# A change to a kernel

A Trainium2 kernel in raw Bass. Each change is traced through the code before it is run; then its result is given, and at the end why.

## The kernel

This version passes the check below. Parts that the changes do not touch are left out, as marked.

~~~python
from contextlib import ExitStack
import concourse.bass as bass
from concourse import mybir
from concourse.alu_op_type import AluOpType as ALU
ACT = mybir.ActivationFunctionType
AX = mybir.AxisListType
F32, F16, I32, U32 = mybir.dt.float32, mybir.dt.float16, mybir.dt.int32, mybir.dt.uint32
ds = bass.ds
P = 128
N, D = 3125, 256
T = 25
LAST = N - (T - 1) * P
NP = T * P
KT = D // P
# ... lines 15 to 17 left out
CH = 2 * ((P * C1 + T * (2 * P - 1)) // (2 * P))
TURNS = CH // 16
BATCH, BATCH2 = 14, 16
E2, C2 = 32768, 288
BASE, DIGITS = 15, 3
HEADS, DH, KR = 8, 32, 4
QN = HEADS * KR
QKVN = 2 * QN + D
FF = 1024
FM = FF // P
NE, FE = 4, 512
EM = FE // P
GH = 4
ROW2 = 2 * GH + GH * NE
SUMS = GH + GH * NE
PART = 5
PARTS_N = T // PART
GROUPS = T // 4
# ... lines 36 to 41 stand in the diff
LOADS = ["x", "src", "dst", "edge_weight", "L0_gnn_weight", "L0_gnn_gamma", "L0_gnn_beta", "L0_mix_ln1_g",
# ... lines 43 to 46 left out
class Chain:
# ... lines 48 to 53 left out
    def go(self, ins):
        ins.then_inc(self.sem, 1)
        self.n = self.n + 1
    def join(self):
        self.eng.wait_ge(self.sem, self.n)
    def apart(self, count, at_once, step):
# ... lines 60 to 74 left out
    first = max(0, min(STEPS, at - COLUMNS_AT))
# ... lines 76 to 105 left out
def build(nc, A, out):
    with ExitStack() as ctx:
        def sb(name, shape, dt=F32):
            return ctx.enter_context(nc.sbuf_tensor(name, shape, dt))
        def sem(name):
            return ctx.enter_context(nc.semaphore(name))
        X = sb("X", [P, T, D])
        XN = sb("XN", [P, T, D])
        RQ = sb("RQ", [P, 8208])
        RR = sb("RR", [P, 11232])
        RT = sb("RT", [P, 6400])
        def cut(region, start, *shape):
            size = 1
            for s in shape:
                size *= s
            v = region[:, start:start + size]
            if len(shape) == 2:
                return v.rearrange("p (a b) -> p a b", a=shape[0])
            if len(shape) == 3:
                return v.rearrange("p (a b c) -> p a b c", a=shape[0], b=shape[1])
            return v
# ... lines 127 to 135 left out
        BD = cut(RQ, at, KT, QKVN); at += KT * QKVN
        bxb = cut(RQ, at, KT, P); at += KT * P
        SRC = cut(RQ, at, C1).bitcast(I32); at += C1
        DST = cut(RQ, at, C1).bitcast(I32); at += C1
        WT = cut(RQ, at, C1)
# ... lines 141 to 148 stand in the diff
        SRC2I = cut(RR, 5000, C2).bitcast(I32)
# ... lines 150 to 170 stand in the diff
        lhs = [cut(RT, 5376 + P * s, P).bitcast(F16) for s in range(RING)]
        rhs = [cut(RR, 10240 + C2 // 2 * s, C2 // 2).bitcast(F16) for s in range(RING)]
        ROWS = [cut(RT, D * s, D) for s in range(16)]
        SW = [cut(RT, 4096 + P * r, P) for r in range(8)]
        H2T = [cut(RT, 1280 + 1024 * b, KT, 512) for b in range(2)]
# ... lines 176 to 181 stand in the diff
        rowid = sb("rowid", [P, 1])
        ident = sb("ident", [P, P])
        tri = sb("tri", [P, P])
        low = sb("low", [P, P])
        ones = sb("ones", [P, P])
# ... lines 187 to 199 left out
        eb2 = sb("eb2", [NE, D])
# ... lines 201 to 204 left out
        RS = sb("RS", [P, 2048])
        REC = cut(RS, 0, CH + 16, 4)
# ... lines 207 to 213 stand in the diff
        K0, K1, K2 = sb("K0", [P, CH]), sb("K1", [P, CH]), sb("K2", [P, CH])
        K16 = sb("K16", [P, C1], F16)
        KI = sb("KI", [P, C2], I32)
        POSI = sb("POSI", [P, CH], I32)
        VAL = sb("VAL", [P, C2])
        DST_OFF, SRC_OFF = VAL[:, :], KI[:, :].bitcast(F32)
        cnts = sb("cnts", [P, 6, 64])
# ... lines 221 to 227 stand in the diff
        rank = sb("rank", [P, T, NE])
# ... lines 229 to 232 left out
        Y = [y_of(RR, 1600, 4), y_of(RR, 1600 + NE * 4 * D, 4), y_of(RQ, 0, 4), y_of(RQ, NE * 4 * D, 4),
             y_of(xn_flat, 0, 4), y_of(RT, 0, 4), y_of(RT, NE * 4 * D, 1)]
        B = [ctx.enter_context(nc.psum_tensor(f"bank{i}", [P, 512], F32)) for i in range(8)]
# ... lines 236 to 241 stand in the diff
         vec_step, stats_ready, root_ready, cnt_ready, pre_ready, pos1_ready, wxt_ready, wxt_out, wc_ready,
         wc_out, hh_ready, xr_ready, tp_done, t_out, proj_done, proj_out, sup_ready, mlp_in, recs_back,
         kmax_in, kmax_out, exp_go, exp_done, kv_done, kv_out, qc_ready, qt_done, qt_out, at_done, at_out,
# ... lines 245 to 251 stand in the diff
                "vec_step stats_ready root_ready cnt_ready pre_ready pos1_ready wxt_ready wxt_out wc_ready "
                "wc_out hh_ready xr_ready tp_done t_out proj_done proj_out sup_ready mlp_in recs_back "
                "kmax_in kmax_out exp_go exp_done kv_done kv_out qc_ready qt_done qt_out at_done at_out "
# ... lines 255 to 261 stand in the diff
        y_in = [sem(f"y_in{g}") for g in range(GROUPS + 1)]
# ... lines 263 to 269 stand in the diff
                   (bxc[:, :], col(A["L0_mix_bx"], KT)), (fb1[:, :], col(A["L0_mix_b1"], FM)),
# ... lines 271 to 293 left out
        def load_y(eng, g):
            tiles = 4 if g < GROUPS else 1
            for e in range(NE):
                eng.dma_start(Y[g][:, e, :, :], y_dram[e, g * 512:g * 512 + tiles * P, :].rearrange(
                    "(t p) d -> p t d", p=P)).then_inc(y_in[g], 16)
        block = ctx.enter_context(nc.Block())
        @block.sync
        def _(sp):
# ... lines 302 to 307 left out
            for name, tile in (("src", SRC), ("dst", DST), ("edge_weight", WT)):
# ... lines 309 to 316 left out
            p0, c0 = NP // C2, NP % C2
            head = C2 - c0
            full = (E2 - head) // C2
            rest = E2 - head - full * C2
            for r, tile in ((0, SRC2I), (1, DST2I)):
                e = A["L0_ffn_edge_index"][r:r + 1, :]
                sp.dma_start(tile[p0:p0 + 1, c0:C2], e[:, 0:head]).then_inc(edges2_in, 16)
                sp.dma_start(tile[p0 + 1:p0 + 1 + full, :],
                             e[:, head:head + full * C2].rearrange("a (p c) -> (a p) c", c=C2)).then_inc(edges2_in, 16)
                sp.dma_start(tile[p0 + 1 + full:p0 + 2 + full, 0:rest], e[:, E2 - rest:E2]).then_inc(edges2_in, 16)
            def store(t, b):
# ... lines 328 to 333 stand in the diff
                sp.wait_ge(scattered[h], 16 * C1 // 2)
# ... lines 335 to 340 stand in the diff
            sp.wait_ge(tab2_ready, 1)
            sp.dma_start(table2.rearrange("(t p) f -> p t f", p=P), HT).then_inc(tab2_out, 16)
            with sp.Fori(0, GROUPS) as g:
                for e in range(NE):
                    for h in range(2):
                        sp.wait_ge(eo_out, g * 8 + (2 + 2 * e + h + 1))
                        sp.dma_start(y_dram[e, ds((4 * g + 2 * h) * P, 2 * P), :].rearrange("(t p) d -> p t d", p=P),
                                     y_ring[(2 * e + h) % 4].rearrange("p (t d) -> p t d", t=2)).then_inc(y_out[(2 * e + h) % 4], 16)
            for e in range(NE):
                sp.wait_ge(eo_out, 2 + 8 * GROUPS + e + 1)
# ... lines 351 to 365 stand in the diff
            gp.memset(RT[:, 0:CH * 4], 0.0).then_inc(padded, 1)
# ... lines 367 to 369 left out
            gp.memset(X[:, T - 1, :], 0.0).then_inc(padded, 1)
# ... lines 371 to 374 left out
            gp.iota(iota_f[:, :], pattern=[[1, P]], base=0, channel_multiplier=0,
                    allow_small_or_imprecise_dtypes=True).then_inc(consts, 1)
            gp.iota(rowid[:, :], pattern=[[0, 1]], base=0, channel_multiplier=1,
                    allow_small_or_imprecise_dtypes=True).then_inc(consts, 1)
            gp.iota(jrow, pattern=[[2 * P, CH // 2]], base=0, channel_multiplier=0,
                    allow_small_or_imprecise_dtypes=True).then_inc(consts, 1)
# ... lines 381 to 393 stand in the diff
            gp.wait_ge(recs_zeroed, 16)
            at_index = lambda tile, c: bass.IndirectOffsetOnAxis(ap=tile[:, c:c + 1].bitcast(U32), axis=0)
# ... lines 396 to 404 left out
            for j in range(CH):
                if j >= 16:
                    gp.wait_ge(seg_done, j - 15)
# ... lines 408 to 430 stand in the diff
            act.sem_inc(qt_out, 2)
# ... lines 432 to 518 left out
            def gelus(g, e, tiles):
                act.wait_ge(eo_done, (8 * g + 2 * e + 2) if tiles == 4 or e < 2 else 8 * GROUPS + 3 + e)
                for m in range(EM):
                    act.wait_ge(ep_done, 2 + 16 * g + 4 * e + m + 1)
                    act.activation(EHID[e % 2][:, m, 0:P * tiles], B[2 + m % 2][:, 0:P * tiles], ACT.Gelu,
                                   bias=eb1[:, e, m:m + 1], scale=1.0).then_inc(ehid_out, 1)
            def emit(g, e, tiles):
                for h in range(2 if tiles == 4 else 1):
                    n, place, b = (2 * e + h, (2 * e + h) % 4, h) if tiles == 4 else (e, e, e % 2)
                    width = 2 * D if tiles == 4 else D
# ... lines 529 to 562 stand in the diff
# ... lines 563 to 567 left out
# ... lines 568 to 574 stand in the diff
            pe.sem_inc(eo_done, 4)
            pe.wait_ge(consts, N_CONSTS)
            def prefix(k, keys):
                pe.wait_ge(cnt_ready, k)
                mm(B[7][:, 0:keys], tri[:, :], cnts[:, 0, 0:keys], start=True, stop=True)
                mm(B[7][:, 64:64 + keys], ones[:, :], cnts[:, 0, 0:keys], start=True, stop=True).then_inc(pre_ready, 1)
            prefix(1, T)
            pe.wait_ge(weights_in, 16 * len(weights))
            for k in range(KT):
                for m in range(KT):
                    last = tr(B[k][:, P * m:P * m + P], Wx[:, m, P * k:P * k + P], ident[:, :])
# ... lines 586 to 591 left out
            for k in range(KT):
                last = mm(B[4][:, 0:QKVN], bxb[:, k, :], BD[:, k, :], start=(k == 0), stop=(k == KT - 1))
            last.then_inc(wc_ready, 1)
            pe.wait_ge(wc_out, 3)
            def turn(t, b):
# ... lines 597 to 599 left out
                for k in range(4):
                    last = tr(B[b][:, P * k:P * k + P], ring_n[b][:, P * k:P * k + P], ident[:, :])
# ... lines 602 to 690 left out
            for t in range(T):
                last = mm(B[4][:, 0:D], ones[:, :], AG[:, t, :], start=(t == 0), stop=(t == T - 1))
            last.then_inc(bn_done, 1)
            for t in range(T):
# ... lines 695 to 697 left out
                last = mm(B[5][:, 0:D], ones[0:n, :], SQ[0:n, t, :], start=(t == 0), stop=(t == T - 1))
            last.then_inc(bn_done, 1)
            def turn3(t, b):
                pe.wait_ge(n3_ready, t + 1)
                pe.wait_ge(t3_out, 2 * t + 2)
                for k in range(KT):
                    last = tr(B[b][:, P * k:P * k + P], ring_n[b][:, P * k:P * k + P], ident[:, :])
                last.then_inc(tp3_done, 1)
            def project3(t, b):
                pe.wait_ge(t3_out, 4 + 2 * t + 2)
                pe.wait_ge(h_out, t + 1)
                for k in range(KT):
                    last = mm(B[2 + b][:, 0:GH * NE], ring_t[b][:, k, :], Wg[:, k, :], start=(k == 0), stop=(k == KT - 1))
                last.then_inc(h_done, 1)
# ... lines 712 to 743 stand in the diff
                    n, b = (2 * e + h, h) if tiles == 4 else (e, e % 2)
                    pe.wait_ge(eo_out, 8 * g + n + 1)
                    for j in range(2 if tiles == 4 else 1):
                        for k in range(EM):
# ... lines 748 to 788 stand in the diff
            v = Chain(ve, vec_step)
            ts, tt, stt, cp = ve.tensor_scalar, ve.tensor_tensor, ve.scalar_tensor_tensor, ve.tensor_copy
            red, scan = ve.tensor_reduce, ve.tensor_tensor_scan
            ve.sem_inc(proj_out, 2)
            ve.sem_inc(at_out, 2)
# ... lines 794 to 800 stand in the diff
            ve.wait_ge(padded, 7)
            ts(SRC2I, flat_i[:, :], NP - 1, None, ALU.min).then_inc(padded2, 1)
            ts(DST2I, flat_i[:, :], NP - 1, None, ALU.min).then_inc(padded2, 1)
# ... lines 804 to 1110 left out
                    moved(n)
# ... lines 1112 to 1117 stand in the diff
            first_, goes_on = (FLG[:, i, :] for i in range(2))
# ... lines 1119 to 1146 left out
            small_w = lambda i: attn_w[:, i, :].unsqueeze(1).to_broadcast([P, T, GH * NE])
            by_head = lambda a: a.rearrange("p t (h e) -> p t h e", e=NE)
            for i in range(2):
# ... lines 1150 to 1183 stand in the diff
            v(cp(total, B[7][:, 64:64 + T]))
            v(scan(upto, total, total, 0.0, ALU.add, ALU.max))
            v(tt(end, upto, total, ALU.subtract))
            v(tt(end, end, count, ALU.add))
            v(tt(end, end, B[7][:, 0:T], ALU.add))
# ... lines 1189 to 1254 stand in the diff
            v(ve.reciprocal(small[:, 0:T * GH], small[:, 0:T * GH]))
            inv = small[:, 0:T * GH].rearrange("p (t h) -> p t h", t=T)
            v(tt(by_head(nodes2), by_head(msg), inv.unsqueeze(3).to_broadcast([P, T, GH, NE]), ALU.mult))
# ... lines 1258 to 1283 left out
            tt(gates[:, :, :], gates[:, :, :], gstat[:, :, 0:1].to_broadcast([P, T, NE]), ALU.subtract).then_inc(gate_go, 1)
            ve.wait_ge(gate_done, 1)
            v(tt(gates[:, :, :], rank[:, :, :], nodes3[:, :, 4:8], ALU.mult))
            v(red(gstat[:, :, 0], gates[:, :, :], AX.X, ALU.add))
            v(cp(small[:, 0:T], gstat[:, :, 0]))
# ... lines 1289 to 1305 stand in the diff
def kernel(**inputs):
# ... lines 1307 to 1319 left out
~~~

## The check

Each version is built for the chip and then run in the instruction-level simulator with its race detector on. The run must end, and the outputs must be finite and agree with the reference within bounds. A version can fail by a data race, a semaphore race, a deadlock, NaN or inf, wrong values, a read of memory that it has not written, or a refusal by the build. The simulator fills memory that was never written with NaN and refuses most reads of bytes that still belong to an earlier tile.

## Change 1, to the kernel above

~~~diff
--- before.py
+++ after.py
@@ -36,6 +36,8 @@
 RING, LEAD = 6, 6
 PASS_AT, PREFIX_AT, COLUMNS_AT, STEPS = (None, 0, 216), 10, 32, 176
 BUNCH = 8
+PIECES = ((0, 48), (48, 96), (96, 144), (144, 192), (192, 240), (240, 272), (272, 288))
+ORDER = (2, 3, 4, 0, 1, 5, 6)
 HC = C2 // GROUPS
 BIG = 1.0e30
 ROUND = 12582912.0
@@ -141,8 +143,8 @@
         QKV = cut(RQ, 0, T, QKVN)
         AG = XN[:, :, :]
         X2T = XN[:, :, :].rearrange("p t d -> p (t d)").rearrange("p (k n) -> p k n", k=KT)
-        of_place = [cut(RT, 5376 + 64 * s, 64).bitcast(F16) for s in range(8)]
-        of_tile = [cut(RT, 5888 + 16 * s, 16).bitcast(F16)[:, 0:T] for s in range(8)]
+        of_place = [cut(RT, 4992 + 512 * s, 512).bitcast(F16).rearrange("p (k c) -> p k c", c=BUNCH) for s in range(2)]
+        of_tile = [cut(RT, 6016 + 100 * s, 100).bitcast(F16).rearrange("p (k c) -> p k c", c=BUNCH) for s in range(2)]
         EW1 = cut(RQ, 0, NE, KT * FE).rearrange("p e (k n) -> p e k n", k=KT)
         EW2 = cut(RQ, NE * KT * FE, NE, EM * D).rearrange("p e (k n) -> p e k n", k=EM)
         counts = RR[:, 0:C1 * T // 2].bitcast(F16)
@@ -150,21 +152,28 @@
         DST2I = cut(RR, 5300, C2).bitcast(I32)
         jrow = cut(RR, 5600, CH // 2)
         W1s = cut(RR, 0, KT, FF)
-        bunches = [cut(RR, 6400 + 512 * i, 512).bitcast(F16).rearrange("p (k c) -> p k c", c=BUNCH) for i in range(5)]
+        bunches = [cut(RR, 6912 + 512 * i, 512).bitcast(F16).rearrange("p (k c) -> p k c", c=BUNCH) for i in range(5)]
         which, of_edge, of_chunk = bunches[0], bunches[1:3], bunches[3:5]
         of_dst, of_src = ([cut(RR, start + 512 * i, 512).bitcast(F16).rearrange("p (k c) -> p k c", c=BUNCH)
                            for i in range(2)] for start in (4096, 5120))
-        dst16, src16 = (cut(RR, 9328 + C2 // 2 * i, C2 // 2).bitcast(F16) for i in range(2))
-        place16 = cut(RR, 8960, C2 // 2).bitcast(F16)
-        lo16 = cut(RR, 8960 + C2 // 2, CH // 2).bitcast(F16)
+        dst16, src16 = (cut(RR, 9836 + C2 // 2 * i, C2 // 2).bitcast(F16) for i in range(2))
+        place16 = cut(RR, 9472, C2 // 2).bitcast(F16)
+        lo16 = cut(RR, 9616, CH // 2).bitcast(F16)
         HID = [cut(RR, 2048 + 4096 * b, FM, 512) for b in range(2)]
         SQ = cut(RR, 0, T, D)
         G = cut(RR, 0, C2, ROW2)
-        MF, MB, AD = (cut(RR, C2 * (ROW2 + GH * i), C2, GH) for i in range(3))
+        tile16 = cut(RR, 9472, C2 // 2).bitcast(F16)
+        own, ad, esc = (cut(RR, 7424 + 192 * i, 48, GH) for i in range(3))
+        drop = cut(RR, 8000, 48, 2 * GH)
+        crow = cut(RR, 9816, ROW2)
+        carried = cut(RR, 9840, T, ROW2)
+        head = cut(RR, 10944, ROW2)
+        blank = cut(RR, 6400, T + 1, ROW2)
         FLG = cut(RR, C2 * (ROW2 + 3 * GH), 2, C2)
         nodes = cut(RR, 0, T, ROW2)
         nodes2 = cut(RR, T * ROW2, T, GH * NE)
         nodes3 = cut(RR, T * (ROW2 + GH * NE), T, GH * NE)
+        nexp = cut(RR, T * (ROW2 + 2 * GH * NE), T, 2 * GH)
         tmp_s = RT[:, 0:13 * C1]
         stat = cut(RT, 0, 3, D)
         ring_s = [cut(RT, 768 + D * b, D) for b in range(2)]
@@ -176,6 +185,7 @@
         W2s = cut(RT, 3328, FM, D)
         EHID = [cut(RT, 16 * ROW2 + 2048 * b, EM, 512) for b in range(2)]
         crows = cut(RT, 16 * ROW2 + 4096, GH, P)
+        weight = cut(RT, 4992, GH, P)
         iota = sb("iota", [P, 512], F16)
         iota_f = sb("iota_f", [P, P])
         flat_i = sb("flat_i", [P, C2], I32)
@@ -207,7 +217,7 @@
         diag = [cut(xn_flat, NE * 4 * D + 8 * P * b, 2, 4 * P).rearrange("p e (t n) -> p e t n", t=4) for b in range(2)]
         gT = [RS[0:NE, 512 * b:512 * b + 512] for b in range(2)]
         M2 = cut(RS, 0, P)
-        MADD = [cut(RS, P * (1 + i), P) for i in range(2)]
+        MADD = cut(RS, P, P)
         DG = cut(RS, 3 * P, GH, P)
         HT = cut(RS, 7 * P, T, ROW2)
         DG2 = cut(RS, 7 * P + T * ROW2, GH, P)
@@ -221,7 +231,8 @@
         blk_i = sb("blk_i", [P, CH // 2], I32)
         DSTS = sb("DSTS", [P, C2])
         SRCSI = sb("SRCSI", [P, C2], I32)
-        dedge = sb("dedge", [P, 1])
+        dedge, nedge = sb("dedge", [P, 1]), sb("nedge", [P, 1])
+        headi, corri = sb("headi", [P, 1], I32), sb("corri", [P, 1], I32)
         endi = sb("endi", [P, T], I32)
         small = sb("small", [P, 256])
         gates = sb("gates", [P, T, NE])
@@ -236,6 +247,7 @@
         table1 = nc.dram_tensor("table1", [NP, D], F32, kind="Internal").ap()
         recs = nc.dram_tensor("recs", [P * CH, 4], F32, kind="Internal").ap()
         table2 = nc.dram_tensor("table2", [NP, ROW2], F32, kind="Internal").ap()
+        corr = nc.dram_tensor("corr", [NP + P, ROW2], F32, kind="Internal").ap()
         sums2 = nc.dram_tensor("sums2", [P * C2, ROW2], F32, kind="Internal").ap()
         y_dram = nc.dram_tensor("y_dram", [NE, NP, D], F32, kind="Internal").ap()
         (consts, padded, padded2, x_in, edges1_in, edges2_in, recs_zeroed, bd_zeroed, weights_in, signs,
@@ -245,7 +257,7 @@
          n2_ready, tp2_done, t2_out, hp_done, hid_out, op_done, fx_added, bias_added, op_added, perm_ready, perm_used, place_ready, pick_ready, hist_ready, hist_used,
          sorted2_ready, edge_in, idx2_ready, ends_ready, chunks_ready, sw_ready, seg_done,
          seg_added, bn_go, bn_done, act_bn, experts_in, n3_ready, tp3_done, t3_out, h_done, h_out,
-         tab2_ready, tab2_out, carry_go, carry_done, esc_go, esc_done, sums_ready, sums_out,
+         tab2_ready, tab2_out, carry_go, carry_done, esc_go, esc_done, sums_ready, sums_out, head_in, corr_blank, corr_zeroed, corr_ready, corr_out, corr_in, node_go, node_done,
          nodes_in, gate_go, gate_done, ep_done, ehid_out, eo_done, eo_out, gates_ready, gt_done, gt_out, diag_ready, gb_done, gb_added, combined, out_done) = (
             sem(n) for n in (
                 "consts padded padded2 x_in edges1_in edges2_in recs_zeroed bd_zeroed weights_in signs "
@@ -255,7 +267,7 @@
                 "n2_ready tp2_done t2_out hp_done hid_out op_done fx_added bias_added op_added perm_ready perm_used place_ready pick_ready hist_ready hist_used "
                 "sorted2_ready edge_in idx2_ready ends_ready chunks_ready sw_ready seg_done "
                 "seg_added bn_go bn_done act_bn experts_in n3_ready tp3_done t3_out h_done h_out "
-                "tab2_ready tab2_out carry_go carry_done esc_go esc_done sums_ready sums_out "
+                "tab2_ready tab2_out carry_go carry_done esc_go esc_done sums_ready sums_out head_in corr_blank corr_zeroed corr_ready corr_out corr_in node_go node_done "
                 "nodes_in gate_go gate_done ep_done ehid_out eo_done eo_out gates_ready gt_done gt_out diag_ready gb_done gb_added combined out_done").split())
         sup_out = [sem(f"sup_out{b}") for b in range(2)]
         y_out = [sem(f"y_out{i}") for i in range(4)]
@@ -263,7 +275,7 @@
         scattered = [sem(f"scattered{h}") for h in range(2)]
         slot = [sem(f"slot{i}") for i in range(16)]
         rows2_in = [sem(f"rows2_in{h}") for h in range(2)]
-        N_CONSTS = 10
+        N_CONSTS = 11
         col = lambda v, k: v.rearrange("(k p) -> p k", k=k)
         weights = [(g1[:, :], col(A["L0_mix_ln1_g"], KT)), (b1[:, :], col(A["L0_mix_ln1_b"], KT)),
                    (g2[:, :], col(A["L0_mix_ln2_g"], KT)), (b2[:, :], col(A["L0_mix_ln2_b"], KT)),
@@ -328,6 +340,9 @@
                 sp.wait_ge(sup_ready, t + 1)
                 sp.dma_start(table1[ds(t * P, P), :], ring_s[b]).then_inc(sup_out[b], 16)
             tiles_in_pairs(sp, store)
+            sp.wait_ge(corr_blank, 2)
+            sp.dma_start(corr.rearrange("(p t) f -> p (t f)", p=P), blank.rearrange("p t f -> p (t f)")).then_inc(corr_zeroed, 16)
+            sp.wait_ge(corr_zeroed, 16)
             sp.dma_start(W1s, A["L0_mix_W1"].rearrange("(k p) n -> p k n", p=P)).then_inc(mlp_in, 16)
             sp.dma_start(W2s, A["L0_mix_W2"].rearrange("(k p) n -> p k n", p=P)).then_inc(mlp_in, 16)
             for h in range(2):
@@ -335,6 +350,7 @@
             sp.dma_start(REC[:, 0:CH, :], recs.rearrange("(p c) f -> p c f", p=P)).then_inc(recs_back, 16)
             sp.wait_ge(sorted2_ready, 1)
             sp.dma_start(dedge[1:P, 0:1], DSTS[0:P - 1, C2 - 1:C2]).then_inc(edge_in, 16)
+            sp.dma_start(nedge[0:P - 1, 0:1], DSTS[1:P, 0:1]).then_inc(edge_in, 16)
             sp.wait_ge(seg_added, 4 + CH // 2)
             sp.dma_start(EW1, A["L0_ffn_W1"].rearrange("e (k p) n -> p e k n", p=P)).then_inc(experts_in, 16)
             sp.dma_start(EW2, A["L0_ffn_W2"].rearrange("e (k p) n -> p e k n", p=P)).then_inc(experts_in, 16)
@@ -351,15 +367,21 @@
                 sp.dma_start(y_dram[e, (T - 1) * P:NP, :], y_ring[e][:, 0:D]).then_inc(y_out[e], 16)
             for s in range(4):
                 sp.wait_ge(y_out[s], 16 + 16 * (2 * GROUPS + 1))
-            sp.wait_ge(sums_out, 16)
-            for g in range(2, GROUPS + 1):
+            for g in (2, 3, 4):
                 load_y(sp, g)
-            for g in range(GROUPS):
-                sp.wait_ge(combined, g + 1)
-                sp.dma_start(out[g * 512:(g + 1) * 512, :].rearrange("(t p) d -> p t d", p=P),
-                             X[:, 4 * g:4 * g + 4, :]).then_inc(out_done, 16)
-            sp.wait_ge(combined, GROUPS + 1)
-            sp.dma_start(out[(T - 1) * P:N, :], X[0:LAST, T - 1, :]).then_inc(out_done, 16)
+            sp.wait_ge(sums_out, 16 * len(PIECES))
+            load_y(sp, 0)
+            sp.wait_ge(corr_out, 16)
+            sp.dma_start(carried, corr[0:NP, :].rearrange("(t p) f -> p t f", p=P)).then_inc(corr_in, 16)
+            for g in (1, 5, 6):
+                load_y(sp, g)
+            for i, g in enumerate(ORDER):
+                sp.wait_ge(combined, i + 1)
+                if g < GROUPS:
+                    sp.dma_start(out[g * 512:(g + 1) * 512, :].rearrange("(t p) d -> p t d", p=P),
+                                 X[:, 4 * g:4 * g + 4, :]).then_inc(out_done, 16)
+                else:
+                    sp.dma_start(out[(T - 1) * P:N, :], X[0:LAST, T - 1, :]).then_inc(out_done, 16)
             sp.wait_ge(out_done, 16 * (GROUPS + 1))
         @block.gpsimd
         def _(gp):
@@ -381,13 +403,17 @@
             gp.memset(ones[:, :], 1.0).then_inc(consts, 1)
             gp.memset(epsc[:, :], EPS).then_inc(consts, 1)
             gp.memset(dedge[:, :], -1.0).then_inc(consts, 1)
+            gp.memset(nedge[:, :], -1.0).then_inc(consts, 1)
             gp.memset(BD, 0.0).then_inc(bd_zeroed, 1)
+            gp.memset(blank, 0.0).then_inc(corr_blank, 1)
+            gp.wait_ge(corr_blank, 1)
+            gp.memset(blank[:, :, 0:GH], -BIG).then_inc(corr_blank, 1)
             gp.memset(hmask[:, :], 1.0).then_inc(consts, 1)
-            gp.wait_ge(consts, 8)
+            gp.wait_ge(consts, 9)
             hm = hmask[:, :].rearrange("p (h d) -> p h d", h=HEADS)
             gp.affine_select(out=hm, in_=hm, compare_op=ALU.is_ge, fill=0.0, base=0,
                              pattern=[[-KR, HEADS], [0, DH]], channel_multiplier=1).then_inc(consts, 1)
-            gp.wait_ge(consts, 9)
+            gp.wait_ge(consts, 10)
             gp.affine_select(out=hm, in_=hm, compare_op=ALU.is_ge, fill=0.0, base=KR - 1,
                              pattern=[[KR, HEADS], [0, DH]], channel_multiplier=-1).then_inc(consts, 1)
             gp.wait_ge(pos1_ready, 1)
@@ -408,23 +434,19 @@
                 gp.indirect_dma_start(ROWS[j % 16], None, table1, at_index(POSI, j)).then_inc(slot[j % 16], 16)
             gp.wait_ge(tab2_out, 16)
             gp.wait_ge(idx2_ready, 1)
+            gp.indirect_dma_start(head, None, table2, at_index(headi, 0)).then_inc(head_in, 16)
             for c in range(C2):
                 h, turn = c // BATCH2 % 2, c // (2 * BATCH2)
                 if c % BATCH2 == 0 and turn:
                     gp.wait_ge(rows2_in[h], 16 * BATCH2 * turn)
                 gp.indirect_dma_start(G[:, c, :], None, table2, at_index(SRCSI, c)).then_inc(rows2_in[h], 16)
-            gp.wait_ge(sums_ready, 1)
-            gp.dma_start(sums2.rearrange("(p c) f -> p c f", p=P), G).then_inc(sums_out, 16)
-            gp.wait_ge(sums_out, 16)
+            gp.wait_ge(sums_out, 16 * len(PIECES))
             gp.wait_ge(ends_ready, 1)
             for t in range(T):
-                gp.indirect_dma_start(
-                    nodes[:, t, :], None, sums2,
-                    bass.IndirectOffsetOnAxis(ap=endi[:, t:t + 1].bitcast(U32), axis=0)).then_inc(nodes_in, 16)
-            for s in range(4):
-                gp.wait_ge(y_out[s], 16 + 16 * 4)
-            for g in range(2):
-                load_y(gp, g)
+                if t == 16:
+                    gp.wait_ge(corr_ready, 1)
+                    gp.indirect_dma_start(corr, at_index(corri, 0), crow, None).then_inc(corr_out, 16)
+                gp.indirect_dma_start(nodes[:, t, :], None, sums2, at_index(endi, t)).then_inc(nodes_in, 16)
         @block.scalar
         def _(act):
             act.sem_inc(t_out, 6)
@@ -529,34 +551,52 @@
                     act.wait_ge(eo_done, 4 + 8 * g + n + 1)
                     act.wait_ge(y_out[place], 16 + 32 * g + (16 * (e // 2) if tiles == 4 else 0))
                     act.activation(y_ring[place][:, 0:width], B[4 + b][:, 0:width], ACT.Copy).then_inc(eo_out, 1)
-            def moe(g, tiles):
+            def moe(g, tiles, between=None):
                 gelus(g, 0, tiles)
                 for e in range(NE):
                     if e + 1 < NE:
                         gelus(g, e + 1, tiles)
                     emit(g, e, tiles)
-            with act.Fori(0, GROUPS) as g:
+                    if between and e == 1:
+                        between()
+            def piece_out(k):
+                first, last = PIECES[k]
+                act.wait_ge(sums_ready, k + 1)
+                act.dma_start(sums2.rearrange("(p c) f -> p c f", p=P)[:, first:last, :], G[:, first:last, :]).then_inc(sums_out, 16)
+            def piece(k):
+                act.wait_ge(esc_go, k + 1)
+                width = PIECES[k][1] - PIECES[k][0]
+                act.activation(drop[:, 0:width, :], drop[:, 0:width, :], ACT.Exp).then_inc(esc_done, 1)
+                if k:
+                    piece_out(k - 1)
+            moe(0, 4)
+            for g in range(1, GROUPS - 1):
                 moe(g, 4)
+                piece(g - 1)
+            moe(GROUPS - 1, 4, lambda: piece(GROUPS - 2))
             moe(GROUPS, 1)
-            act.wait_ge(esc_go, 1)
-            act.activation(G[:, :, GH:2 * GH], MF, ACT.Exp).then_inc(esc_done, 1)
+            piece(GROUPS - 1)
+            piece(GROUPS)
+            piece_out(GROUPS)
+            act.wait_ge(carry_go, 4)
+            act.activation(weight, weight, ACT.Exp, scale=-1.0).then_inc(esc_done, 1)
+            act.wait_ge(node_go, 1)
+            act.activation(nexp, nexp, ACT.Exp).then_inc(node_done, 1)
             root(5, gstat[:, :, 1], gstat[:, :, 1])
             act.wait_ge(gate_go, 1)
             act.activation(rank[:, :, :], gates[:, :, :], ACT.Exp).then_inc(gate_done, 1)
             act.wait_ge(gates_ready, 1)
-            for g in range(GROUPS + 1):
+            for i, g in enumerate(ORDER):
                 width = 4 * P if g < GROUPS else P
-                act.wait_ge(gt_done, g + 1)
-                if g >= 2:
-                    act.wait_ge(gb_done, g - 1)
-                act.activation(gT[g % 2][:, 0:width], B[g % 2][0:NE, 0:width], ACT.Copy).then_inc(gt_out, 1)
-                if g == 0:
+                act.wait_ge(gt_done, i + 1)
+                if i >= 2:
+                    act.wait_ge(gb_done, i - 1)
+                act.activation(gT[i % 2][:, 0:width], B[i % 2][0:NE, 0:width], ACT.Copy).then_inc(gt_out, 1)
+                if i == 0:
                     act.wait_ge(eo_done, 4 + 8 * GROUPS + NE)
-                for j in range(4 if g < GROUPS else 1):
-                    for e in range(2):
-                        last = act.activation(diag[g % 2][:, e, j, :], ident[:, :], ACT.Copy,
-                                              scale=gates[:, 4 * g + j, 2 + e:3 + e])
-                    last.then_inc(diag_ready, 1)
+                for j in range(0, 4 if g < GROUPS else 1, 2):
+                    act.activation(diag[i % 2][:, 0, j, :], ident[:, :], ACT.Copy,
+                                   scale=gates[:, 4 * g + j, 3:4]).then_inc(diag_ready, 1)
         @block.tensor
         def _(pe):
             mm, tr = nc.tensor.matmul, nc.tensor.transpose
@@ -568,7 +608,6 @@
             pe.sem_inc(hp_done, 16)
             pe.sem_inc(op_done, 8)
             pe.sem_inc(perm_used, RING)
-            pe.sem_inc(hist_used, 8)
             pe.sem_inc(tp3_done, 2)
             pe.sem_inc(h_done, 2)
             pe.sem_inc(ep_done, 2)
@@ -712,32 +751,23 @@
             tiles_ahead(pe, turn3, project3)
             pe.wait_ge(carry_go, 1)
             mm(B[6][:, 0:2 * P], ones[:, :], DG[:, 0:2, :].rearrange("p a b -> p (a b)"), start=True, stop=True).then_inc(carry_done, 1)
-            def carry_scores():
-                pe.wait_ge(carry_go, 2)
-                mm(B[1][:, 0:GH], M2, small[:, 0:GH], start=True, stop=True)
-                mm(B[6][:, :], ones[:, :], DG.rearrange("p a b -> p (a b)"), start=True, stop=True).then_inc(carry_done, 1)
-                pe.wait_ge(carry_go, 3)
-                mm(B[7][:, :], ones[:, :], DG2.rearrange("p a b -> p (a b)"), start=True, stop=True).then_inc(carry_done, 1)
-            def carry_sums():
-                pe.wait_ge(carry_go, 4)
-                mm(B[1][:, 32:32 + SUMS], M2, small[:, 32:32 + SUMS], start=True, stop=True).then_inc(carry_done, 1)
             pe.wait_ge(experts_in, 32)
-            def histogram(g, some):
-                known = isinstance(g, int)
+            def histogram(some):
                 for j in some:
-                    pe.wait_ge(hist_ready, g * HC + j + 1)
-                    mm(B[0][:, 0:T], of_place[j % 8], of_tile[j % 8], start=(known and g == 0 and j == 0),
-                       stop=(known and g == GROUPS - 1 and j == HC - 1), skip_group_check=True).then_inc(hist_used, 1)
-            def first(g, e, tiles):
+                    b = j // BUNCH
+                    pe.wait_ge(hist_ready, b + 1)
+                    mm(B[0][:, 0:T], of_place[b % 2][:, :, j % BUNCH], of_tile[b % 2][:, :, j % BUNCH], start=(j == 0),
+                       stop=(j == C2 - 1), skip_group_check=True).then_inc(hist_used, 1)
+            def first(g, e, tiles, counting):
                 n = P * tiles
                 for m in range(EM):
                     pe.wait_ge(ehid_out, 16 * g + 4 * e + m + 1)
                     for k in range(KT):
                         last = mm(B[2 + m % 2][:, 0:n], EW1[:, e, k, P * m:P * m + P],
-                                  X2T[:, k, ds(g * 512, n)], start=(k == 0), stop=(k == KT - 1))
+                                  X2T[:, k, g * 512:g * 512 + n], start=(k == 0), stop=(k == KT - 1))
                     last.then_inc(ep_done, 1)
-                    if tiles == 4:
-                        histogram(g, range(12 * e + 3 * m, 12 * e + 3 * m + 3))
+                    if counting:
+                        histogram(range(72 * e + 18 * m, 72 * e + 18 * m + 18))
             def second(g, e, tiles):
                 pe.wait_ge(ehid_out, 2 + 16 * g + 4 * e + 4)
                 for h in range(2 if tiles == 4 else 1):
@@ -748,41 +778,49 @@
                             last = mm(B[4 + b][:, D * j:D * j + D], EHID[e % 2][:, k, P * (2 * h + j):P * (2 * h + j) + P],
                                       EW2[:, e, k, :], start=(k == 0), stop=(k == EM - 1))
                     last.then_inc(eo_done, 1)
-            def moe(g, tiles):
-                first(g, 0, tiles)
+            def moe(g, tiles, counting=False):
+                first(g, 0, tiles, counting)
                 for e in range(NE):
                     if e + 1 < NE:
-                        first(g, e + 1, tiles)
+                        first(g, e + 1, tiles, counting)
                     second(g, e, tiles)
-            moe(0, 4)
-            with pe.Fori(1, GROUPS - 1) as g:
+            moe(0, 4, counting=True)
+            prefix(5, T)
+            for g in range(1, GROUPS):
                 moe(g, 4)
-            moe(GROUPS - 1, 4)
-            prefix(5, T)
             moe(GROUPS, 1)
-            carry_scores()
-            carry_sums()
+            pe.wait_ge(carry_go, 2)
+            mm(B[6][:, :], ones[:, :], DG.rearrange("p a b -> p (a b)"), start=True, stop=True).then_inc(carry_done, 1)
+            pe.wait_ge(carry_go, 3)
+            mm(B[7][:, :], ones[:, :], DG2.rearrange("p a b -> p (a b)"), start=True, stop=True).then_inc(carry_done, 1)
+            pe.wait_ge(carry_go, 5)
+            for h in range(GH):
+                last = mm(B[1][:, 5 * h:5 * h + 5], weight[:, h, :], small[:, 32 + 5 * h:37 + 5 * h], start=True, stop=True)
+            last.then_inc(carry_done, 1)
             pe.wait_ge(gates_ready, 1)
-            def turn_gates(g):
-                if g >= 2:
-                    pe.wait_ge(gt_out, g - 1)
+            def turn_gates(i):
+                g = ORDER[i]
+                if i >= 2:
+                    pe.wait_ge(gt_out, i - 1)
                 for j in range(4 if g < GROUPS else 1):
-                    last = tr(B[g % 2][0:NE, P * j:P * j + P], gates[:, 4 * g + j, :], ident[:, :])
+                    last = tr(B[i % 2][0:NE, P * j:P * j + P], gates[:, 4 * g + j, :], ident[:, :])
                 last.then_inc(gt_done, 1)
             turn_gates(0)
-            for g in range(GROUPS + 1):
-                if g < GROUPS:
-                    turn_gates(g + 1)
-                pe.wait_ge(gt_out, g + 1)
-                if g >= 2:
-                    pe.wait_ge(gb_added, g - 1)
+            diags = 0
+            for i, g in enumerate(ORDER):
+                if i < GROUPS:
+                    turn_gates(i + 1)
+                pe.wait_ge(gt_out, i + 1)
+                if i >= 2:
+                    pe.wait_ge(gb_added, i - 1)
                 pe.wait_ge(y_in[g], 16 * NE)
                 for j in range(4 if g < GROUPS else 1):
-                    pe.wait_ge(diag_ready, 4 * g + j + 1)
-                    o = B[2 + 2 * (g % 2) + j // 2][:, D * (j % 2):D * (j % 2) + D]
-                    mm(o, gT[g % 2][:, P * j:P * j + P], eb2[:, :], start=True, stop=False)
-                    mm(o, diag[g % 2][:, 0, j, :], Y[g][:, 2, j, :], start=False, stop=False)
-                    last = mm(o, diag[g % 2][:, 1, j, :], Y[g][:, 3, j, :], start=False, stop=True)
+                    o = B[2 + 2 * (i % 2) + j // 2][:, D * (j % 2):D * (j % 2) + D]
+                    last = mm(o, gT[i % 2][:, P * j:P * j + P], eb2[:, :], start=True, stop=(j % 2 == 1))
+                    if j % 2 == 0:
+                        diags = diags + 1
+                        pe.wait_ge(diag_ready, diags)
+                        last = mm(o, diag[i % 2][:, 0, j, :], Y[g][:, 3, j, :], start=False, stop=True)
                 last.then_inc(gb_done, 1)
         @block.vector
         def _(ve):
@@ -794,7 +832,7 @@
             ve.sem_inc(op_added, 2)
             ve.sem_inc(seg_added, 4)
             ve.sem_inc(h_out, 2)
-            ve.wait_ge(consts, 10)
+            ve.wait_ge(consts, N_CONSTS)
             v(ts(ident[:, :], iota_f[:, :], rowid[:, 0:1], None, ALU.is_equal))
             v(ts(tri[:, :], iota_f[:, :], rowid[:, 0:1], None, ALU.is_gt))
             v(ts(low[:, :], iota_f[:, :], rowid[:, 0:1], None, ALU.is_lt))
@@ -1112,6 +1150,7 @@
             add(CH // 2 - 1, at_block[(CH // 2 - 1) % 8])
             moved(2)
             v(ts(SRCSI[:, :], SRC_OFF, 2048.0, None, ALU.add))
+            v(cp(headi[:, :], DSTS[:, 0:1]))
             ve.sem_inc(idx2_ready, 1)
             ve.sem_inc(sorted2_ready, 1)
             ve.wait_ge(seg_added, 4 + CH // 2)
@@ -1150,34 +1189,39 @@
                 v(tt(nodes2, HT[:, :, 2 * GH:ROW2], small_w(i), ALU.mult))
                 v(red(HT[:, :, GH * i:GH * i + GH], by_head(nodes2), AX.X, ALU.add))
             ve.sem_inc(tab2_ready, 1)
-            ve.wait_ge(edge_in, 16)
+            ve.wait_ge(edge_in, 32)
             v(tt(first_[:, 1:C2], DSTS[:, 1:C2], DSTS[:, 0:C2 - 1], ALU.not_equal))
-            v(tt(first_[:, 0:1], DSTS[:, 0:1], dedge[:, 0:1], ALU.not_equal))
+            v(ve.memset(first_[:, 0:1], 0.0))
             v(ts(goes_on, first_, -1.0, 1.0, ALU.mult, ALU.add))
-            v(ve.memset(goes_on[:, 0:1], 1.0))
             v(ts(DG[:, 0, :], ident[:, :], DSTS[:, 0:1], None, ALU.mult))
             ts(DG[:, 1, :], ident[:, :], DSTS[:, C2 - 1:C2], None, ALU.mult).then_inc(carry_go, 1)
             ve.wait_ge(carry_done, 1)
             v(stt(M2, B[6][:, 0:P], DSTS[:, C2 - 1:C2], tri[:, :], ALU.is_equal, ALU.mult))
-            v(stt(MADD[0], B[6][:, P:2 * P], DSTS[:, 0:1], low[:, :], ALU.is_equal, ALU.mult))
-            v(ts(MADD[0], MADD[0], BIG, BIG, ALU.mult, ALU.subtract))
-            v(ts(MADD[1], M2, BIG, BIG, ALU.mult, ALU.subtract))
+            v(stt(MADD, B[6][:, P:2 * P], DSTS[:, 0:1], low[:, :], ALU.is_equal, ALU.mult))
+            v(ts(MADD, MADD, BIG, BIG, ALU.mult, ALU.subtract))
             bar = K2[:, 0:C2]
-            bar_back = K1[:, 0:C2]
-            held = K0[:, 0:C2]
             v(ts(bar, goes_on, BIG, BIG, ALU.mult, ALU.subtract))
-            v(ve.memset(bar_back[:, C2 - 1:C2], 0.0))
-            v(cp(bar_back[:, 0:C2 - 1], bar[:, 1:C2]))
-            v(ts(held, first_, -1.0, 1.0, ALU.mult, ALU.add))
-            v(scan(held, held, held, 1.0, ALU.mult, ALU.mult))
-            tile, lo = VAL[:, :], KI[:, :].bitcast(F32)
+            crosses, apart, spare = (small[:, 8 + i:9 + i] for i in range(3))
+            v(tt(crosses, DSTS[:, 0:1], dedge[:, :], ALU.is_equal))
+            v(tt(apart, DSTS[:, 0:1], nedge[:, :], ALU.not_equal))
+            v(tt(crosses, crosses, apart, ALU.mult))
+            v(ts(spare, rowid[:, :], float(NP), None, ALU.add))
+            v(tt(apart, DSTS[:, 0:1], spare, ALU.subtract))
+            v(tt(crosses, crosses, apart, ALU.mult))
+            v(tt(spare, spare, crosses, ALU.add))
+            v(cp(corri[:, :], spare))
+            tile = VAL[:, :]
             floor_div(tile, DSTS[:, :], P)
-            v(stt(lo, tile, -float(P), DSTS[:, :], ALU.mult, ALU.add))
-            for j in range(C2):
-                ve.wait_ge(hist_used, j + 1)
-                ts(of_place[j % 8], iota[:, 0:P], lo[:, j:j + 1], None, ALU.is_equal)
-                ts(of_tile[j % 8], iota[:, 0:T], tile[:, j:j + 1], None, ALU.is_equal).then_inc(hist_ready, 1)
-            ve.wait_ge(hist_used, 8 + C2)
+            v(stt(K16[:, 0:C2], tile, -float(P), DSTS[:, :], ALU.mult, ALU.add))
+            v(cp(tile16, tile))
+            for b in range(C2 // BUNCH):
+                if b >= 2:
+                    ve.wait_ge(hist_used, BUNCH * (b - 1))
+                some = slice(BUNCH * b, BUNCH * b + BUNCH)
+                tt(of_place[b % 2], which, K16[:, some].unsqueeze(1).to_broadcast([P, P, BUNCH]), ALU.is_equal)
+                tt(of_tile[b % 2], which[:, 0:T, :], tile16[:, some].unsqueeze(1).to_broadcast([P, T, BUNCH]),
+                   ALU.is_equal).then_inc(hist_ready, 1)
+            ve.wait_ge(hist_used, C2)
             count, total, upto, end = (cnts[:, i, 0:T] for i in range(4))
             cp(count, B[0][:, 0:T]).then_inc(cnt_ready, 1)
             ve.wait_ge(pre_ready, 5)
@@ -1189,66 +1233,83 @@
             v(ts(end, end, -1.0, None, ALU.add))
             v(cp(endi[:, :], end))
             ve.sem_inc(ends_ready, 1)
-            for h in range(2):
-                ve.wait_ge(rows2_in[h], 16 * C2 // 2)
-            def largest(k, into, src, barrier):
+            peak = lambda c: G[:, c, 0:GH]
+            ve.wait_ge(head_in, 16)
+            for k, (c0, c1) in enumerate(PIECES):
+                w = c1 - c0
+                here = slice(c0, c1)
+                for h in range(2):
+                    ve.wait_ge(rows2_in[h], 16 * BATCH2 * ((c1 // BATCH2 + 1 - h) // 2))
+                if k:
+                    v(cp(small[:, 4:8], ad[:, c0 - PIECES[k - 1][0] - 1, :]))
+                else:
+                    v(cp(small[:, 4:8], head[:, GH:2 * GH]))
+                v(tt(own[:, 0:w, :], G[:, here, GH:2 * GH], first_[:, here].unsqueeze(2).to_broadcast([P, w, GH]), ALU.mult))
                 for h in range(GH):
-                    v.go(scan(into(h), barrier, src(h), (-BIG if k is None else small[:, k + h:k + h + 1]), ALU.add, ALU.max))
+                    v.go(scan(ad[:, 0:w, h], goes_on[:, here], own[:, 0:w, h], small[:, 4 + h:5 + h], ALU.mult, ALU.add))
                 v.join()
+                v(tt(own[:, 0:w, :], G[:, here, 0:GH], ad[:, 0:w, :], ALU.add))
+                v(stt(esc[:, 0:w, :], own[:, 0:w, :], 0.2, own[:, 0:w, :], ALU.mult, ALU.max))
+                for h in range(GH):
+                    v.go(scan(G[:, here, h], bar[:, here], esc[:, 0:w, h], (G[:, c0 - 1, h:h + 1] if k else -BIG), ALU.add, ALU.max))
+                v.join()
+                some_bar = bar[:, here].unsqueeze(2).to_broadcast([P, w, GH])
+                if k:
+                    v(tt(drop[:, 0:w, 0:GH], G[:, c0 - 1:c1 - 1, 0:GH], some_bar, ALU.add))
+                else:
+                    v(ve.memset(drop[:, 0:1, 0:GH], -BIG))
+                    v(tt(drop[:, 1:w, 0:GH], G[:, c0:c1 - 1, 0:GH], bar[:, c0 + 1:c1].unsqueeze(2).to_broadcast([P, w - 1, GH]), ALU.add))
+                v(tt(drop[:, 0:w, 0:GH], drop[:, 0:w, 0:GH], G[:, here, 0:GH], ALU.subtract))
+                tt(drop[:, 0:w, GH:2 * GH], esc[:, 0:w, :], G[:, here, 0:GH], ALU.subtract).then_inc(esc_go, 1)
+                ve.wait_ge(esc_done, k + 1)
+                share = drop[:, 0:w, GH:2 * GH]
+                v.go(cp(G[:, here, GH:2 * GH], share))
+                m = G[:, here, 2 * GH:ROW2].rearrange("p c (h e) -> p c h e", e=NE)
+                v(tt(m, m, share.unsqueeze(3).to_broadcast([P, w, GH, NE]), ALU.mult))
+                for h in range(GH):
+                    for f in [GH + h] + [2 * GH + NE * h + e for e in range(NE)]:
+                        v.go(scan(G[:, here, f], drop[:, 0:w, h], G[:, here, f], (G[:, c0 - 1, f:f + 1] if k else 0.0), ALU.mult, ALU.add))
+                v.join()
+                ve.sem_inc(sums_ready, 1)
             def edge_rows(diag, edge):
                 for h in range(GH):
                     v.go(ts(diag[:, h, :], ident[:, :], edge[:, h:h + 1], None, ALU.mult))
                 v.join()
                 ve.sem_inc(carry_go, 1)
-            def carried_in(n):
-                v(tt(crows, B[6 + n][:, :].rearrange("p (h q) -> p h q", h=GH),
-                     MADD[n].unsqueeze(1).to_broadcast([P, GH, P]), ALU.add))
-                v(red(small[:, 16 + 4 * n:20 + 4 * n], crows, AX.X, ALU.max))
-            v(tt(MB, G[:, :, GH:2 * GH], first_.unsqueeze(2).to_broadcast([P, C2, GH]), ALU.mult))
+            by_five = lambda a: a.rearrange("p (h f) -> p h f", f=NE + 1)
+            v(cp(small[:, 0:GH], G[:, C2 - 1, 0:GH]))
+            edge_rows(DG, small[:, 0:GH])
+            v.go(cp(by_five(small[:, 32:32 + SUMS])[:, :, 0:1], G[:, C2 - 1, GH:2 * GH].unsqueeze(2)))
+            v(cp(by_five(small[:, 32:32 + SUMS])[:, :, 1:NE + 1], G[:, C2 - 1, 2 * GH:ROW2].rearrange("p (h e) -> p h e", e=NE)))
+            ve.wait_ge(carry_done, 2)
+            v(tt(crows, B[6][:, :].rearrange("p (h q) -> p h q", h=GH), MADD.unsqueeze(1).to_broadcast([P, GH, P]), ALU.add))
+            v(red(crow[:, 0:GH], crows, AX.X, ALU.max))
+            edge_rows(DG2, crow[:, 0:GH])
+            ve.wait_ge(carry_done, 3)
             for h in range(GH):
-                v.go(scan(AD[:, :, h], goes_on, MB[:, :, h], 0.0, ALU.mult, ALU.add))
+                v.go(ts(weight[:, h, :], B[7][:, P * h:P * h + P], small[:, h:h + 1], 0.0, ALU.subtract, ALU.max))
             v.join()
-            v(cp(small[:, 0:GH], AD[:, C2 - 1, :]))
-            fwd = (lambda h: MF[:, :, h], lambda h: G[:, :, h], bar)
-            back = (lambda h: MB[:, ::-1, h], lambda h: G[:, ::-1, h], bar_back[:, ::-1])
-            largest(None, *fwd)
-            edge_rows(DG, MF[:, C2 - 1, :])
-            largest(None, *back)
-            edge_rows(DG2, MB[:, 0, :])
-            ve.wait_ge(carry_done, 2)
-            v(cp(small[:, 8:8 + GH], B[1][:, 0:GH]))
-            for h in range(GH):
-                v.go(stt(AD[:, :, h], held, small[:, 8 + h:9 + h], AD[:, :, h], ALU.mult, ALU.add))
+            ve.sem_inc(carry_go, 1)
+            ve.wait_ge(esc_done, len(PIECES) + 1)
+            tt(weight, weight, M2.unsqueeze(1).to_broadcast([P, GH, P]), ALU.mult).then_inc(carry_go, 1)
+            ve.wait_ge(carry_done, 4)
+            v.go(cp(crow[:, GH:2 * GH].unsqueeze(2), by_five(B[1][:, 0:SUMS])[:, :, 0:1]))
+            v(cp(crow[:, 2 * GH:ROW2].rearrange("p (h e) -> p h e", e=NE), by_five(B[1][:, 0:SUMS])[:, :, 1:NE + 1]))
+            ve.sem_inc(corr_ready, 1)
+            ve.wait_ge(corr_in, 16)
+            ve.wait_ge(nodes_in, 16 * T)
+            most = nodes3[:, :, 0:GH]
+            v(tt(most, nodes[:, :, 0:GH], carried[:, :, 0:GH], ALU.max))
+            v.go(tt(nexp[:, :, 0:GH], nodes[:, :, 0:GH], most, ALU.subtract))
+            v(tt(nexp[:, :, GH:2 * GH], carried[:, :, 0:GH], most, ALU.subtract))
+            ve.sem_inc(node_go, 1)
+            ve.wait_ge(node_done, 1)
+            for part, times in ((nodes, nexp[:, :, 0:GH]), (carried, nexp[:, :, GH:2 * GH])):
+                v.go(tt(part[:, :, GH:2 * GH], part[:, :, GH:2 * GH], times, ALU.mult))
+                v.go(tt(by_head(part[:, :, 2 * GH:ROW2]), by_head(part[:, :, 2 * GH:ROW2]),
+                        times.unsqueeze(3).to_broadcast([P, T, GH, NE]), ALU.mult))
             v.join()
-            carried_in(0)
-            largest(16, *fwd)
-            ve.wait_ge(carry_done, 3)
-            carried_in(1)
-            largest(20, *back)
-            v(tt(MF, MF, MB, ALU.max))
-            v(tt(MF, MF, AD, ALU.add))
-            v(stt(MB, MF, 0.2, MF, ALU.mult, ALU.max))
-            v(tt(AD, AD, G[:, :, 0:GH], ALU.add))
-            v(stt(MF, AD, 0.2, AD, ALU.mult, ALU.max))
-            tt(MF, MF, MB, ALU.subtract).then_inc(esc_go, 1)
-            ve.wait_ge(esc_done, 1)
-            ee = G[:, :, GH:2 * GH]
-            for h in range(GH):
-                m = G[:, :, 2 * GH + NE * h:2 * GH + NE * h + NE]
-                v.go(tt(m, m, ee[:, :, h:h + 1].to_broadcast([P, C2, NE]), ALU.mult))
-            v.join()
-            for f in range(SUMS):
-                v.go(scan(G[:, :, GH + f], goes_on, G[:, :, GH + f], 0.0, ALU.mult, ALU.add))
-            v.join()
-            v(cp(small[:, 32:32 + SUMS], G[:, C2 - 1, GH:ROW2]))
-            ve.sem_inc(carry_go, 1)
-            ve.wait_ge(carry_done, 4)
-            v(cp(small[:, 64:64 + SUMS], B[1][:, 32:32 + SUMS]))
-            for f in range(SUMS):
-                v.go(stt(G[:, :, GH + f], held, small[:, 64 + f:65 + f], G[:, :, GH + f], ALU.mult, ALU.add))
-            v.join()
-            ve.sem_inc(sums_ready, 1)
-            ve.wait_ge(nodes_in, 16 * T)
+            v(tt(nodes[:, :, GH:ROW2], nodes[:, :, GH:ROW2], carried[:, :, GH:ROW2], ALU.add))
             den, msg = nodes[:, :, GH:2 * GH], nodes[:, :, 2 * GH:ROW2]
             v(ts(den, den, 1e-16, None, ALU.add))
             v(cp(small[:, 0:T * GH].rearrange("p (t h) -> p t h", t=T), den))
@@ -1289,17 +1350,18 @@
             v(ve.reciprocal(small[:, 0:T], small[:, 0:T]))
             v(tt(gates[:, :, :], gates[:, :, :], small[:, 0:T].unsqueeze(2).to_broadcast([P, T, NE]), ALU.mult))
             ve.sem_inc(gates_ready, 1)
-            for g in range(GROUPS + 1):
+            for i, g in enumerate(ORDER):
                 ve.wait_ge(y_in[g], 16 * NE)
-                for e in range(2):
+                for e in range(NE):
                     for j in range(4 if g < GROUPS else 1):
                         t = 4 * g + j
-                        v.go(stt(X[:, t, :], Y[g][:, e, j, :], gates[:, t, e:e + 1], X[:, t, :], ALU.mult, ALU.add))
+                        if e < 3 or j % 2 == 1:
+                            v.go(stt(X[:, t, :], Y[g][:, e, j, :], gates[:, t, e:e + 1], X[:, t, :], ALU.mult, ALU.add))
                     v.join()
-                ve.wait_ge(gb_done, g + 1)
+                ve.wait_ge(gb_done, i + 1)
                 for k in range(2 if g < GROUPS else 1):
                     tiles = X[:, 4 * g + 2 * k:min(T, 4 * g + 2 * k + 2), :].rearrange("p t d -> p (t d)")
-                    v.go(tt(tiles, tiles, B[2 + 2 * (g % 2) + k][:, 0:(2 * D if g < GROUPS else D)], ALU.add))
+                    v.go(tt(tiles, tiles, B[2 + 2 * (i % 2) + k][:, 0:(2 * D if g < GROUPS else D)], ALU.add))
                 v.join()
                 ve.sem_inc(gb_added, 1)
                 ve.sem_inc(combined, 1)
~~~

### Trace

1. Inventory, in diff order.
   - Constants: `PIECES` and `ORDER` are new.
   - RT/RR cuts: `of_place`, `of_tile`, `bunches`, `dst16`, `src16`, `place16` and `lo16` move. `tile16`, `own`, `ad`, `esc`, `drop`, `crow`, `carried`, `head`, `blank`, `nexp` and `weight` are new. `MADD` is single.
   - Tensors and semaphores: `nedge`, `headi`, `corri`, DRAM `corr`, eight semaphores, `N_CONSTS` 11.
   - SP: zeroes `corr`, loads `nedge`, loads all Y groups in a new order and reads `carried`.
   - GpSimd: blank memsets, head gather, corr scatter.
   - ACT: moe unrolled with `piece`, a weight exp, a node exp, fewer diags.
   - PE: the whole histogram in moe(0), carry matmuls, gates by `ORDER`.
   - Vector: bunched histogram, online softmax by pieces, correction, combine.

2. RR addresses. G is 288*24 = 6912 columns. `bunches` run 6912..9472, `place16`/`tile16` 9472..9616. `lo16` starts at 9616 and `dst16` at 9836, so does `lo16` overlap it? `C1` is left out. The scatter halves are `C1//2` columns in batches of 14, which suggests 392. Then CH = 2*((50176+6375)//256) = 440 and `lo16` ends at 9836 exactly. `src16` ends at 10124, below `rhs` at 10240. No overlap at that size.

3. Piece scratch. `own`, `ad`, `esc` fill 7424..8000 and `drop` 8000..8384. `which` is 6912..7424 and stays intact for the histogram. `crow` is 9816..9840, `carried` 9840..10440, `head` 10944..10968, FLG 10368..10944. `carried` overlaps FLG, but its DMA waits `corr_out`, which follows `corr_ready` and the last flag reads. `head` lies on old `rhs` slots; its gather waits `idx2_ready`, raised after `moved(2)`.

4. `blank` is 26*24 = 624 columns, 6400..7024, reaching 112 columns into `which`. The DMA out waits `corr_blank` 2, and SP waits `corr_zeroed` before issuing W1s. HID[1] covers 6144..10240, so the one-hots that use `which` must be built after the MLP, hence after this DMA. The lines that write `which`, and any earlier user of 6400..7024, are left out; the printed lines show no collision. The second memset waits for the first, and 3328*24 elements equal 128*624.

5. Constants. `nedge` adds one increment: `hmask` becomes the ninth, the selects wait 9 and 10, and the total is 11 = `N_CONSTS`. The Vector wait is updated.

6. Histogram. Bunch 0 and bunch 1 write freely; b=2 waits `hist_used` 8, which is bunch 0 read; b=35 waits 272. PE takes j = 72e+18m.. for 18 columns, the last being 270..287, and `hist_ready` reaches 36. Start is at j=0 and stop at j=287, in B[0] alone while the experts use 2..5. The removed `sem_inc(hist_used, 8)` matches the new waits. `of_place` 4992..6016 and `of_tile` 6016..6216 clear EHID (ends 4480) and `crows` (ends 4992). `prefix(5,T)` waits for the count, and that copy needs only moe(0)'s matmuls. No cycle.

7. Row waits. c1=48 is three batches: h0 waits 2*256, h1 waits 256. Could a later batch fill those counts? GpSimd issues batch 4 only after h0 reaches 512, and batch 3 only after h1 reaches 256. At c1=272, 17 batches give 9 and 8; at 288, 9 and 9. The thresholds are full totals.

8. Online softmax. Piece 0 has `first_`=0 and `goes_on`=1 at column 0, starting from the ad half of `head`, which is the table row of DSTS[:,0]. `own` and `ad` give `esc`. The max scan restarts through `bar` = -BIG. `drop` holds previous max plus bar minus new max, and column 0 gives a decay of zero. Piece 1 takes `ad[:, 47]` and `G[:, 47, h]`; piece 6 takes `G[:, 271, f]`. Each sum scan is decay*state + value. Exponents are nonpositive apart from rounding, so inf does not arise. `ad` is copied to small 4..7 before it is overwritten.

9. ACT and Vector handshakes. `esc_go` counts 1..7. ACT runs pieces 0..3 after moe 1..4, piece 4 inside moe(5), then 5 and 6. `piece_out(k-1)` waits `sums_ready` k, raised before `esc_go` k+1. No later instruction writes a finished piece until all seven `sums_out` (112) have arrived. Moe never waits on a later piece, and the pieces need no PE work. No deadlock.

10. Carry counts. `carry_go` is 1 (DG), 2 (DG again), 3 (DG2), 4 (weight joined), 5 (times M2). ACT waits 4, PE waits 5. `esc_done` reaches 8 = `len(PIECES)+1`. The matmul sums p over weight[p,h,q] with M2 for q>p. For a q without carry, B[7] is near -BIG, the clip gives 0, exp gives 1 and M2 gives 0: finite. The four small groups in B[1] each start and stop on disjoint columns, so clearing bits loses nothing, consistent with the Trainium skill's PSUM page.

11. Correction rows. A crossing segment's row goes to its node only where the next partition starts with another node, so at most one partition writes that row. The others use NP+p, inside 3328. The zeroing of `corr` precedes the scatter through SP's later DMAs, `edge_in` and Vector. Untouched rows hold -BIG and zeros, making their factor zero. `nexp` is 1400..1600, just below Y[0].

12. Y loads. Groups 2, 3 and 4 go into RQ and XN after every `y_out`, so the weights and X2T are finished. Y[0] is 1600..5696 after `sums_out` 112. Y[1] is 5696..9792 and covers G column 287, which the carry reads; it loads after `corr_out`. `Y[6]` overlaps `weight`, also after `corr_out`. GpSimd's nodes at 0..600 are separate. `corr_ready` does not wait for the gathers that are held at t=16.

13. Combine. Diags are 2 per full group, 13 in all, and PE's `diags` counts the same. The tensor path takes expert 3 for even j, Vector takes experts 0..2 everywhere and expert 3 for odd j: each once. Reuse waits use i, not g, with the same distance of two. `out_done` totals seven transfers.

14. SBUF growth is three one-column tensors; the total cannot be formed. The new operands are legal: the ACT DMA is HWDGE, GpSimd touches only SBUF and DRAM, and the PSUM reads are by Vector.

15. No fault follows from the printed lines. The riskiest new access is `blank` overlapping `which`, closed on the printed side by `sp.wait_ge(corr_zeroed, 16)` before the MLP loads. Next comes `carried` over FLG, closed by `sp.wait_ge(corr_out, 16)`. The forecast is a pass, with the left-out early uses of RR as the remaining doubt.

Verdict before the run: it passes the check (chance of passing: 77 in 100).

### Result

The version passed the check. It also gave the right result on a Trainium2 chip.

## Why change 1 passed

A near version failed with a data race:

~~~text
RaceCondition: Single-core race (core 0)
WRITE(RR) without proper synchronization with prior op READ(RR) which is DVE instruction #3058, but this WRITE is only synchronized with DVE instructions through #3057. The current op is SDMA packets on HWDGE queue of SP (qSPDynamicHW) engines 0,1,2,3,4,5,6,7,8,9,10,11,12,13,14,15 (#118 on engine 0).
Prior Instruction I-22558 : DVE TensorCopy out=[dt.float32@small_set:[[256, 128], [1, 4]]] in=[dt.float32@RR_set+6888:[[11232, 128], [1, 4]]]  update:S[vec_step]++1
[cut]
~~~

From that version to this one:

~~~diff
--- before.py
+++ after.py
@@ -371,9 +371,8 @@
                 load_y(sp, g)
             sp.wait_ge(sums_out, 16 * len(PIECES))
-            for g in (0, 1):
-                load_y(sp, g)
+            load_y(sp, 0)
             sp.wait_ge(corr_out, 16)
             sp.dma_start(carried, corr[0:NP, :].rearrange("(t p) f -> p t f", p=P)).then_inc(corr_in, 16)
-            for g in (5, 6):
+            for g in (1, 5, 6):
                 load_y(sp, g)
             for i, g in enumerate(ORDER):
~~~

`Y[1]` is the place that could most easily break. It starts at RR column 1600 + 4096 = 5696 and ends at 9792, so it covers G column 287, at 287·24 = 6888..6912.

After the last piece raises `sums_ready`, Vector still reads that column: `v(cp(small[:, 0:GH], G[:, C2 - 1, 0:GH]))`, then the two `by_five` copies. `sums_out` at 112 proves that the seven stores landed, and orders Vector only up to that increment.

The near version issued `load_y` for groups 0 and 1 right after it. The message names this pair: a DVE TensorCopy from RR+6888 into `small`, four columns, against an SP queue write synchronized only through #3057, while the read is #3058.

The passing version keeps only `load_y(sp, 0)` there; `Y[0]`, 1600..5696, stops below the column. Group 1 follows `sp.wait_ge(corr_out, 16)`. That semaphore comes from the scatter behind `corr_ready`, which Vector raises after all three reads have joined. The same wait holds `carried` back from FLG.

The rule, from the message and the code: a DMA into reused bytes needs a wait reached after the last compute read of them by another engine, and a finished store does not cover a later read.

The trace in hindsight. The forecast was right. Step 12 decided it: it placed `Y[1]` at 5696..9792 over G column 287, which the carry reads, and tied its load to `corr_out`. That is the pair in the near version's message. Step 15 ranked `blank` over `which` and then `carried` as riskiest, though the near run shows `Y[1]` was the fragile place. Step 2 took `C1` = 392 from the batch size, a guess, and step 4 rested on left-out early users of 6400..7024. The pass shows that no overlap there broke this run; it does not by itself give the value of `C1`.

To carry over. When a change loads new data into a region once its stores have finished, list every later compute read of those columns too, down to the last column, and check that the load's wait is raised after the final one.
